# A change to a kernel

A Trainium2 kernel in raw Bass. Each change is traced through the code before it is run; then its result is given, and at the end why.

## The kernel

This version passes the check below. Parts that the changes do not touch are left out, as marked.

~~~python
from contextlib import ExitStack
import concourse.bass as bass
from concourse import mybir
ALU = mybir.AluOpType
ACT = mybir.ActivationFunctionType
AX = mybir.AxisListType
F32 = mybir.dt.float32
BF16 = mybir.dt.bfloat16
I32 = mybir.dt.int32
U32 = mybir.dt.uint32
P = 128
EPS = 1e-5
CONV_B, BG_F, BG_I, FORGET, CONV_W, LN_G, LN_B, COND, CENT, SMALL = 0, 3, 6, 9, 12, 24, 32, 40, 42, 50
def ge(eng, sem, value):
    if isinstance(value, int) and value <= 0:
        return
    eng.wait_ge(sem, value)
def ge_apart(eng, sem, value, passed):
    ge(eng, sem, value)
    if not isinstance(value, int):
        eng.sem_inc(passed, 1)
def adaln_block_kernel(nc, x_d, WiT_d, WgT_d, WoT_d, small_d, w1_d, b1_d, w2_d, b2_d, wmod_d, out_d):
    B, T, D = x_d.shape
    HID = WgT_d.shape[0]
    E, _, F = w1_d.shape
    TC = 256
    NC = T // TC
    NJ = TC // P
    NI = B * NJ
    NT = B * T // P
    HH = HID - P
    FJ = F // P
    G = 3
    NP = NT + E - 1
    RING = 6
    HALF = RING // 2
    PAY = 2 * D + 4
    REG = B * T + P
    NM = 4 * G
    assert B == 2 and HH == 64 and D == P and T % TC == 0 and (NP - 3) % RING == 0
    ctx = ExitStack()
    with ctx:
        def sb(name, shape, dt=F32):
            return ctx.enter_context(nc.sbuf_tensor(name, shape, dt))
        def ps(name):
            return ctx.enter_context(nc.psum_tensor(name, [P, 512], F32))
        def sem(name):
            return ctx.enter_context(nc.semaphore(name))
        rows_d = nc.dram_tensor("rows_d", [E * REG + (E - 1) * P, PAY], F32, kind="Internal").ap()
# ... lines 50 to 57 left out
        small = sb("small", [P, SMALL])
        wmod = sb("wmod", [P, 6 * D])
        w1 = sb("w1", [P, E * F])
        b2B = sb("b2B", [P, E * D])
        ident = sb("ident", [P, P])
# ... lines 63 to 68 left out
        empty = sb("empty", [P, PAY])
# ... lines 70 to 85 left out
        gg = sb("gg", [P, G, T])
# ... lines 87 to 100 left out
        h2 = sb("h2", [P, NI, D])
        h2T = sb("h2T", [P, NI, P])
        pay = sb("pay", [P, 2, NI, PAY])
        am = sb("am", [P, NI])
        oh = sb("oh", [P, 2, NI, E])
        em = sb("em", [P, NI])
        O = sb("O", [P, B, NC * NJ, E], BF16)
        w2 = up[:, :, :].rearrange("p g t -> p (g t)")[:, 0:E * F]
        b1B = gg[:, :, :].rearrange("p g t -> p (g t)")[:, 0:E * F]
        base = sb("base", [P, E])
        place = sb("place", [P, NI * E])
        placef = sb("placef", [P, NI])
        placei = sb("placei", [P, 2, NI], U32)
        s8 = sb("s8", [P, 4, E])
        s8i = sb("s8i", [P, 2, E], I32)
        freei = sb("freei", [P, E], I32)
# ... lines 117 to 123 left out
        og = sb("og", [P, RING, D])
        gs = sb("gs", [P, 2, D])
        t1 = sb("t1", [P, 2, D])
        xT = sb("xT", [P, P])[:, :]
        ta = sb("ta", [P, 2])
        al = sb("al", [P, 2])
        hs = sb("hs", [P, F])[:, :]
        hTs = sb("hTs", [P, F])[:, :]
        psT = [ps("psT0"), ps("psT1")]
        psM = [ps(f"psM{g}") for g in range(G)]
        psA = ps("psA")
        psO = [ps("psO0"), ps("psO1")]
        psH, psHT, psY = psM[0], psM[1], [psO[0], psO[1]]
        s_small, s_wmod, s_wi, s_wg, s_wo = sem("small_in"), sem("wmod_in"), sem("wi_in"), sem("wg_in"), sem("wo_in")
        s_x = [sem(f"x{c}_in") for c in range(NC)]
        s_ew, s_out = sem("experts_in"), sem("out_written")
        s_id0, s_const, s_zero, s_iota = sem("ident_zeroed"), sem("ident"), sem("zeroed"), sem("iotas")
        s_cond, s_silu, s_siluB, s_mod, s_modev = sem("cond_tanh"), sem("silu"), sem("siluB"), sem("mod_mm"), sem("mod_copied")
        s_prep, s_dexp, s_decay, s_wog, s_wgd = sem("prep"), sem("decay_exp"), sem("decay"), sem("wo_gated"), sem("wg_diag")
# ... lines 143 to 149 left out
        s_v, s_xin, s_scan, s_carry, s_g = sem("gated_beta"), sem("rec_in"), sem("scan"), sem("carry"), sem("gelu_h")
# ... lines 151 to 154 left out
        s_rt, s_O, s_row = sem("route_steps"), sem("onehot"), [sem(f"rows_written{h}") for h in range(2)]
        s_dummy, s_free = sem("empty_pages_written"), sem("free_rows")
        s_tab, s_tabs = sem("table_steps"), sem("tables")
        s_passed = [sem(f"{e}_passed") for e in ("dve", "pool", "sp")]
        s_six = sem("scatter_index")
        s_gat = [sem(f"gathered{q}") for q in range(RING)]
        s_sct = [sem(f"scattered{q}") for q in range(RING)]
        s_pt, s_pxT, s_p1, s_ph, s_pht, s_phT, s_p2 = (sem("page_turned"), sem("page_xT"), sem("page_mm1"),
            sem("page_h"), sem("page_h_turned"), sem("page_hT"), sem("page_mm2"))
        s_al, s_t1 = [sem(f"page_alpha{h}") for h in range(2)], [sem(f"page_y{h}") for h in range(2)]
        s_ta, s_gs, s_t2, s_o = sem("page_tanh"), sem("page_gate"), sem("page_yg"), sem("page_out")
        def first_in(c):
            return 0 if c == 0 else NM * c - 6
        def first_gate(c):
            return first_in(c + 1) + 6 if c + 1 < NC else first_in(c) + NM
        def tm(s):
            return bass.ds(s * TC, TC)
        def table(eng, tab, k, n, top):
            return nc.values_load_multi_w_load_instructions(
                tab[0:1, bass.ds(k, n)], engines=[eng.engine], min_val=0, max_val=top,
                skip_runtime_bounds_check_because="the counts that the tables are made of add up to the tokens")[1]
        def experts(eng, k, n):
            return table(eng, eoi, k, n, E - 1)
        def bc(ap, n):
            return ap.unsqueeze(1).to_broadcast([P, n, ap.shape[-1]])
        block = ctx.enter_context(nc.Block())
        @block.sync
        def _(sp):
            sp.dma_start(small[:, :], small_d).then_inc(s_small, 16)
            sp.dma_start(wmod[:, :], wmod_d).then_inc(s_wmod, 16)
            def load_x(c):
                for b in range(B):
                    sp.dma_start(xs[:, c, b * NJ:(b + 1) * NJ, :],
                                 x_d[b, c * TC:(c + 1) * TC, :].rearrange("(j p) d -> p j d", p=P)).then_inc(s_x[c], 16)
            load_x(0)
            sp.dma_start(WiT[:, :], WiT_d).then_inc(s_wi, 16)
            sp.dma_start(WgA[:, :], WgT_d[0:P, :]).then_inc(s_wg, 16)
            for b in range(B):
                sp.dma_start(WgH[b * HH:(b + 1) * HH, :], WgT_d[P:HID, :]).then_inc(s_wg, 16)
            sp.dma_start(WoA[:, :], WoT_d[0:P, :]).then_inc(s_wo, 16)
            for b in range(B):
                sp.dma_start(WoH[b * HH:(b + 1) * HH, :], WoT_d[P:HID, :]).then_inc(s_wo, 16)
            for c in range(1, NC):
                load_x(c)
            sp.dma_start(w1[:, :].rearrange("d (e f) -> d e f", e=E), w1_d.rearrange("e d f -> d e f")).then_inc(s_ew, 16)
            sp.dma_start(b2B[:, :], b2_d.partition_broadcast(P)).then_inc(s_ew, 16)
            sp.wait_ge(s_iota, 2)
            for k in range(E - 1):
                sp.dma_start(rows_d[E * REG + k * P:E * REG + (k + 1) * P, :], empty[:, :]).then_inc(s_dummy, 16)
            sp.wait_ge(s_conv, 9 * NC)
            sp.dma_start(w2.rearrange("p (n d) -> p n d", d=D),
                         w2_d.rearrange("e (j p) d -> p (e j) d", p=P)).then_inc(s_ew, 16)
            sp.wait_ge(s_g, NC)
            sp.dma_start(b1B, b1_d.partition_broadcast(P)).then_inc(s_ew, 16)
            sp.wait_ge(s_free, 1)
            free = table(sp, freei, 0, E, E * REG - P)
            for e in range(E):
                sp.dma_start(rows_d[bass.ds(free[e], P), :], empty[:, :]).then_inc(s_dummy, 16)
            def fetch(k, q, row):
                sp.dma_start(pg[:, q, :], rows_d[bass.ds(row, P), :]).then_inc(s_gat[q], 16)
            sp.wait_ge(s_dummy, 16 * (2 * E - 1))
            for h in range(2):
                sp.wait_ge(s_row[h], 16 * NT // 2)
            sp.wait_ge(s_tabs, 2)
            starts = table(sp, rowi, 0, RING, E * REG + (E - 2) * P)
            for k in range(RING):
# ... lines 221 to 234 left out
        def _(pe):
            pe.wait_ge(s_wmod, 16)
            pe.wait_ge(s_silu, 2)
            for n in range(2):
                mm = pe.matmul(psA[:, 2 * n:2 * n + 2], wmod[:, n * D:(n + 1) * D], silu[:, :], start=True, stop=True)
            mm.then_inc(s_mod, 1)
            pe.wait_ge(s_siluB, B)
            for b in range(B):
                pe.matmul(psO[b][:, :], siluB[:, b, :], wmod[:, 2 * D:6 * D], start=True, stop=True).then_inc(s_mod, 1)
            def turn_x(c):
                for b in range(B):
                    ge(pe, s_h2T, 2 * (c - 5) + b + 1)
                    ge(pe, s_n1, NI * c + NJ * (b + 1))
                    for j in range(NJ):
                        mm = pe.transpose(psT[b][:, j * P:(j + 1) * P], n1[:, b * NJ + j, :], ident[:, :])
                    mm.then_inc(s_xt, 1)
            def project(n, parts):
                ge(pe, s_ev, n - G + 1)
                for out, lhsT, rhs, start, stop in parts:
                    mm = pe.matmul(out, lhsT, rhs, start=start, stop=stop, skip_group_check=True)
                mm.then_inc(s_mm, 1)
# ... lines 256 to 282 left out
            def project_out(c):
                ge(pe, s_g, c + 1)
                ge(pe, s_x1, 2 * c)
                for b in range(B):
                    half = slice(b * HH, (b + 1) * HH)
                    for j in range(NJ):
                        out = psO[b][:, j * D:(j + 1) * D]
                        pe.matmul(out, gh[:, b, j * P:(j + 1) * P], WoAg[:, b, :], start=True, stop=False)
                        mm = pe.matmul(out, gh[half, 2, j * P:(j + 1) * P], WoHg[half, :], start=False, stop=True)
                    mm.then_inc(s_op, 1)
            def turn_h2(c):
                for b in range(B):
                    ge(pe, s_h2, 2 * c + b + 1)
                    ge(pe, s_hT, 2 * min(c + 4, NC - 1) + b + 1)
                    for j in range(NJ):
                        mm = pe.transpose(psT[b][:, j * P:(j + 1) * P], h2[:, b * NJ + j, :], ident[:, :])
                    mm.then_inc(s_h2p, 1)
            def affinities(c):
                ge(pe, s_ar, c)
                ge(pe, s_place, 4 * (c - 1) + 2)
                for b in range(B):
                    ge(pe, s_h2T, 2 * c + b + 1)
                    for j in range(NJ):
                        i = b * NJ + j
                        mm = pe.matmul(psA[:, i * E:(i + 1) * E], h2T[:, i, :], small[:, CENT:CENT + E],
                                       start=True, stop=True)
                mm.then_inc(s_aff, 1)
            def ranks(c):
                ge(pe, s_O, 2 * c + 2)
                ge(pe, s_place, 4 * c)
                ge(pe, s_ar, c + 1)
                onehot = lambda i: O[:, i // NJ, c * NJ + i % NJ, :]
                for i in range(NI + 1):
                    out = psA[:, (NI + i) * E:(NI + i + 1) * E]
                    for n in range(i):
                        mm = pe.matmul(out, ones[:, :], onehot(n), start=(n == 0), stop=(n == NI - 1))
                    if i < NI:
                        mm = pe.matmul(out, below[:, :], onehot(i), start=(i == 0), stop=True)
                mm.then_inc(s_rank, 1)
            pe.wait_ge(s_const, 1)
            for s in range(-2, NC + 3):
                if 0 <= s + 1 < NC:
                    if s < 0:
                        pe.wait_ge(s_wi, 16)
                    project_in(s + 1)
                if s >= 3:
                    affinities(s - 3)
# ... lines 330 to 340 left out
                        pe.wait_ge(s_wog, 3)
                    project_out(s - 1)
                if s + 2 < NC:
                    turn_x(s + 2)
                if 0 <= s - 2 < NC:
                    turn_h2(s - 2)
            def turn_page(k, q, lap):
                pe.wait_ge(s_gat[q], 16 * (lap + 1))
                ge(pe, s_pxT, k)
                pe.transpose(psT[0][:, 0:P], pg[:, q, 0:D], ident[:, :]).then_inc(s_pt, 1)
            def up_page(k, e):
                pe.wait_ge(s_pxT, k + 1)
                ge(pe, s_ph, k)
                pe.matmul(psH[:, :], xT, w1[:, bass.ds(e * F, F)], start=True, stop=True).then_inc(s_p1, 1)
            def turn_h(k):
                pe.wait_ge(s_ph, k + 1)
                ge(pe, s_phT, k)
                for j in range(FJ):
                    mm = pe.transpose(psHT[:, j * P:(j + 1) * P], hs[:, j * P:(j + 1) * P], ident[:, :])
                mm.then_inc(s_pht, 1)
            def down_page(k, q, lap, e):
                pe.wait_ge(s_phT, k + 1)
                ge(pe, s_t1[q % 2], HALF * lap + q // 2)
                for j in range(FJ):
                    mm = pe.matmul(psY[q % 2][:, 0:D], hTs[:, j * P:(j + 1) * P], w2[:, bass.ds(e * F + j * D, D)],
                                   start=(j == 0), stop=(j == FJ - 1))
                mm.then_inc(s_p2, 1)
            pe.wait_ge(s_tabs, 1)
            pe.wait_ge(s_ew, 64)
            turn_page(0, 0, 0)
            es = experts(pe, 0, RING + 1)
            up_page(0, es[0])
            turn_page(1, 1, 0)
            def page(k, q, lap, es):
                turn_h(k)
                if not isinstance(k, int) or k + 1 < NP:
                    up_page(k + 1, es[q + 1])
                if not isinstance(k, int) or k + 2 < NP:
                    turn_page(k + 2, (q + 2) % RING, lap + (q + 2) // RING)
                down_page(k, q, lap, es[q])
            for k in range(RING):
                page(k, k, 0, es)
            with pe.Fori(1, NP // RING) as lap:
                es = experts(pe, lap * RING, RING + 1)
                for q in range(RING):
                    page(lap * RING + q, q, lap, es)
            es = experts(pe, NP // RING * RING, NP % RING)
            for k in range(NP // RING * RING, NP):
                page(k, k % RING, k // RING, es)
        @block.scalar
        def _(act):
            act.wait_ge(s_small, 16)
            act.activation(silu[:, :], small[:, COND:COND + B], ACT.Tanh, scale=0.5).then_inc(s_cond, 1)
            act.wait_ge(s_prep, 3)
            act.activation(decay[:, 1, :], decay[:, 0, :], ACT.Exp).then_inc(s_dexp, 1)
            def scale_hT(c):
                for b in range(B):
                    ge(act, s_xt, 2 * c + b + 1)
                    if c:
                        ge(act, s_mm, first_in(c - 1) + 6)
                    act.activation(hT[:, b, :], psT[b][:, 0:TC], ACT.Identity, bias=modT[:, b:b + 1],
                                   scale=modT[:, 2 + b:3 + b]).then_inc(s_hT, 1)
            def read_in(c):
                for g in range(G):
                    ge(act, s_mm, first_in(c) + g + 1)
                    act.activation(up[:, g, bass.ds(c * TC + 3, TC)], psM[g][:, 0:TC], ACT.Copy).then_inc(s_up, 1)
                    if g == 0:
                        ge(act, s_xin, c - 2)
                    act.activation(uc[:, c % 3, g, :], psM[g][:, 0:TC], ACT.Identity,
                                   bias=small[:, CONV_B + g:CONV_B + g + 1],
                                   scale=small[:, CONV_W + 9 + g:CONV_W + 10 + g]).then_inc(s_ev, 1)
                for g in range(G):
                    ge(act, s_mm, first_in(c) + 3 + g + 1)
                    act.activation(gg[:, g, tm(c)], psM[g][:, 0:TC], ACT.Gelu).then_inc(s_ev, 1)
            def read_gates(c):
                for k in range(6, 12):
                    g = k % 3
                    ge(act, s_mm, first_gate(c) + k - 5)
                    if k == 9:
                        ge(act, s_v, c)
                    act.activation((tf if k < 9 else ti)[:, g, :], psM[k % G][:, 0:TC], ACT.Tanh,
                                   bias=bgh[:, k - 6:k - 5], scale=0.5).then_inc(s_ev, 1)
            def alpha(c):
                ge(act, s_scan, 3 * c)
                for g in range(G):
                    ge(act, s_ev, first_gate(c) + 1 + g)
                    act.activation(av[:, g, :], tf[:, g, :], ACT.Exp, bias=decay[:, 4, g:g + 1],
                                   scale=decay[:, 4, g:g + 1]).then_inc(s_a, 1)
                ge(act, s_a, 3 * c + 3)
                act.activation(tf[:, :, :], av[:, :, :], ACT.Square).then_inc(s_sq, 1)
            def beta(c):
                ge(act, s_y, c + 1)
                act.activation(bt[:, :, :], bt[:, :, :], ACT.Sqrt, bias=epsc[:, :]).then_inc(s_beta, 1)
            def copy_h2T(c):
                for b in range(B):
                    ge(act, s_h2p, 2 * c + b + 1)
                    ge(act, s_aff, c)
                    act.activation(h2T[:, b * NJ:(b + 1) * NJ, :].rearrange("p j t -> p (j t)"), psT[b][:, 0:TC],
                                   ACT.Copy).then_inc(s_h2T, 1)
# ... lines 440 to 456 left out
                if 0 <= s < NC:
                    beta(s)
                if s >= 2:
                    copy_h2T(s - 2)
            def scale_page(k, e):
                act.wait_ge(s_pt, k + 1)
                ge(act, s_p1, k)
                act.activation(xT, psT[0][:, 0:P], ACT.Identity, bias=small[:, bass.ds(LN_B + e, 1)],
                               scale=small[:, bass.ds(LN_G + e, 1)]).then_inc(s_pxT, 1)
            def page(k, q, lap, es):
                act.wait_ge(s_pht, k + 1)
                ge(act, s_p2, k)
                act.activation(hTs, psHT[:, :], ACT.Relu).then_inc(s_phT, 1)
                if not isinstance(k, int) or k + 2 < NP:
                    scale_page(k + 2, es[q + 2])
                act.wait_ge(s_gat[q], 16 * (lap + 1))
                ge(act, s_al[q % 2], HALF * lap + q // 2)
                act.activation(ta[:, q % 2:q % 2 + 1], pg[:, q, 2 * D:2 * D + 1], ACT.Tanh, scale=0.5).then_inc(s_ta, 1)
            act.wait_ge(s_tabs, 1)
            es = experts(act, 0, RING + 2)
            scale_page(0, es[0])
            scale_page(1, es[1])
            for k in range(RING):
                page(k, k, 0, es)
            with act.Fori(1, NP // RING) as lap:
# ... lines 482 to 488 left out
        def _(dve):
            v = dve
            steps = [0]
            def prep(ins):
                ins.then_inc(s_prep, 1)
                steps[0] += 1
                v.wait_ge(s_prep, steps[0])
# ... lines 496 to 514 left out
            def ln_stats(n, c, tile):
                for i in range(NI):
                    v.bn_stats(st[:, n, i, :], tile(i)).then_inc(s_st[n], 1)
                ge_apart(v, s_st[n], NI * c + NI, s_passed[0])
                for i in range(NI):
                    v.bn_aggr(mv[:, n, i, :], st[:, n, i, :]).then_inc(s_mv[n], 1)
            def ln_out(n, c, tile, out, done):
                ge(v, s_rs[n], c + 1)
                for i in range(NI):
                    v.tensor_scalar(out(i), tile(i), mv[:, n, i, 0:1], rs[:, n, i:i + 1], ALU.subtract,
                                    ALU.mult).then_inc(done, 1)
# ... lines 526 to 535 left out
            def residual(c):
                for b in range(B):
                    ge(v, s_op, 2 * c + b + 1)
                    xb = xs[:, c, b * NJ:(b + 1) * NJ, :].rearrange("p j d -> p (j d)")
                    v.tensor_tensor(xb, xb, psO[b][:, 0:NJ * D], ALU.add).then_inc(s_x1, 1)
                v.wait_ge(s_x1, 2 * c + 2)
            def modulated(c):
                ge(v, s_h2p, 2 * c)
                ge(v, s_rm, 2 * c)
                ge(v, s_xn, NI * c)
                ln_out(1, c, lambda i: xs[:, c, i, :], lambda i: h2[:, i, :], s_n2)
            def shift(c):
                for b in range(B):
                    ge(v, s_h2m, 2 * c + b + 1)
                    hb = h2[:, b * NJ:(b + 1) * NJ, :]
                    v.tensor_tensor(hb, hb, bc(sbB[:, b, :], NJ), ALU.add).then_inc(s_h2, 1)
                v.wait_ge(s_h2, 2 * c + 2)
            def rows(c):
                ge(v, s_row[c % 2], 16 * NI * (c // 2))
                ln_out(2, c, lambda i: h2[:, i, :], lambda i: pay[:, c % 2, i, 0:D], s_xn)
                for b in range(B):
                    ge(v, s_rm, 2 * c + b + 1)
                    rb = pay[:, c % 2, b * NJ:(b + 1) * NJ, D:2 * D]
                    v.tensor_tensor(rb, rb, xs[:, c, b * NJ:(b + 1) * NJ, :], ALU.add).then_inc(s_r, 1)
            def gate_input(c):
                ge(v, s_beta, c + 1)
                v.scalar_tensor_tensor(out=vx[:, :, :], in0=ti[:, :, :], scalar=1.0, in1=bt[:, :, :],
                                       op0=ALU.add, op1=ALU.mult).then_inc(s_v, 1)
# ... lines 564 to 576 left out
                v.tensor_copy(hc[:, :], hh[:, :, TC - 1]).then_inc(s_carry, 1)
            def route(c):
                ge(v, s_aff, c + 1)
                aff = psA[:, 0:NI * E].rearrange("p (i e) -> p i e", e=E)
                v.tensor_reduce(am[:, :], aff, AX.X, ALU.max).then_inc(s_am, 1)
                ge(v, s_am, c + 1)
                v.tensor_copy(pay[:, c % 2, :, 2 * D], am[:, :]).then_inc(s_rt, 1)
                v.tensor_tensor(oh[:, 0, :, :], aff, am[:, :].unsqueeze(2).to_broadcast([P, NI, E]),
                                ALU.is_equal).then_inc(s_ar, 1)
                ge(v, s_ar, c + 1)
                v.tensor_tensor(oh[:, 1, :, :], oh[:, 0, :, :], bc(iotaE[:, :], NI), ALU.mult).then_inc(s_rt, 1)
                ge(v, s_rt, 3 * c + 2)
                v.tensor_reduce(em[:, :], oh[:, 1, :, :], AX.X, ALU.min).then_inc(s_rt, 1)
                ge(v, s_rt, 3 * c + 3)
                for b in range(B):
                    v.tensor_tensor(O[:, b, bass.ds(c * NJ, NJ), :], bc(iotaE[:, :], NJ),
                                    em[:, b * NJ:(b + 1) * NJ].unsqueeze(2).to_broadcast([P, NJ, E]),
                                    ALU.is_equal).then_inc(s_O, 1)
            def gates_of_modulation():
                for b in range(B):
                    v.wait_ge(s_mod, 2 + b)
                    prep(v.tensor_copy(gaB[:, b, :], psO[b][:, 0:D]))
                    prep(v.tensor_copy(sbB[:, b, :], psO[b][:, D:2 * D]))
                    prep(v.tensor_scalar(cbB[:, b, :], psO[b][:, 2 * D:3 * D], 1.0, None, ALU.add))
                    v.tensor_copy(gbB[:, b, :], psO[b][:, 3 * D:4 * D]).then_inc(s_modev, 1)
                v.wait_ge(s_modev, 2 + B)
                for gate in (gaB, gbB):
                    prep(v.tensor_scalar(mtmp[:, 0, :, :], gate[:, :, :], -1.0, None, ALU.mult))
                    prep(v.tensor_tensor(mtmp[:, 0, :, :], mtmp[:, 0, :, :], gate[:, :, :], ALU.max))
                    prep(v.tensor_scalar(mtmp[:, 0, :, :], mtmp[:, 0, :, :], 0.25, None, ALU.max))
                    prep(v.tensor_scalar(mtmp[:, 1, :, :], gate[:, :, :], 0.0, 2.0, ALU.is_ge, ALU.mult))
                    prep(v.scalar_tensor_tensor(out=gate[:, :, :], in0=mtmp[:, 1, :, :], scalar=-1.0,
                                                in1=mtmp[:, 0, :, :], op0=ALU.add, op1=ALU.mult))
                prep(v.tensor_tensor(gbdiff[:, :], gbB[:, 1, :], gbB[:, 0, :], ALU.subtract))
                v.wait_ge(s_wo, 48)
                v.scalar_tensor_tensor(out=WoAg[:, :, :], in0=gaB[:, :, :], scalar=0.5, in1=bc(WoA[:, :], B),
                                       op0=ALU.mult, op1=ALU.mult).then_inc(s_wog, 1)
                for b in range(B):
                    half = slice(b * HH, (b + 1) * HH)
                    v.scalar_tensor_tensor(out=WoHg[half, :], in0=WoH[half, :], scalar=0.5, in1=gaB[half, b, :],
                                           op0=ALU.mult, op1=ALU.mult).then_inc(s_wog, 1)
            def decays():
                v.wait_ge(s_wg, 48)
                v.wait_ge(s_zero, 1)
                for n in range(2):
                    o = HID * n + P
                    for b in range(B):
                        half = slice(b * HH, (b + 1) * HH)
                        v.tensor_copy(WgD[half, n, half], WgH[half, o:o + HH]).then_inc(s_wgd, 1)
                v.wait_ge(s_dexp, 1)
                z, s, s2, acc = decay[:, 1, :], decay[:, 0, :], decay[:, 2, :], decay[:, 4, :]
                prep(v.tensor_scalar(s2, z, 2.0, None, ALU.add))
                prep(v.reciprocal(s2, s2))
                prep(v.tensor_tensor(s, z, s2, ALU.mult))
                prep(v.tensor_tensor(s2, s, s, ALU.mult))
                prep(v.tensor_scalar(acc, s2, 1.0 / 17, 1.0 / 15, ALU.mult, ALU.add))
                done = 0
                for n in (13, 11, 9, 7, 5, 3, 1):
                    v.tensor_tensor(acc, acc, s2, ALU.mult).then_inc(s_decay, 1)
                    done += 1
                    v.wait_ge(s_decay, done)
                    prep(v.tensor_scalar(acc, acc, 1.0 / n, None, ALU.add))
                prep(v.tensor_tensor(acc, acc, s, ALU.mult))
                v.scalar_tensor_tensor(out=acc, in0=acc, scalar=-8.0, in1=decay[:, 3, :], op0=ALU.mult,
                                       op1=ALU.add).then_inc(s_decay, 1)
            def places(c):
                ge(v, s_rank, c + 1)
                by_e = lambda a: a.rearrange("p (i e) -> p i e", e=E)
                v.tensor_tensor(by_e(place[:, :]), by_e(psA[:, NI * E:2 * NI * E]), bc(base[:, :], NI),
                                ALU.add).then_inc(s_place, 1)
                v.wait_ge(s_place, 4 * c + 1)
                v.tensor_tensor(base[:, :], base[:, :], psA[:, 2 * NI * E:(2 * NI + 1) * E], ALU.add).then_inc(s_place, 1)
                by_t = place[:, :].rearrange("p (b j e) -> p b j e", b=B, e=E)
                v.tensor_tensor(by_t, by_t, O[:, :, bass.ds(c * NJ, NJ), :], ALU.mult).then_inc(s_place, 1)
                v.wait_ge(s_place, 4 * c + 3)
                v.tensor_reduce(placef[:, :], by_e(place[:, :]), AX.X, ALU.add).then_inc(s_place, 1)
                v.wait_ge(s_place, 4 * c + 4)
                ge(v, s_row[c % 2], 16 * NI * (c // 2))
                v.tensor_copy(placei[:, c % 2, :], placef[:, :]).then_inc(s_dest, 1)
            for s in range(-2, NC + 3):
                ahead = lambda i: xs[:, s + 2, i, :]
                if 0 <= s - 1 < NC:
                    gate_input(s - 1)
                if 0 <= s - 2 < NC:
                    modulated(s - 2)
                if s + 2 < NC:
# ... lines 663 to 683 left out
                if 0 <= s - 2 < NC:
                    rows(s - 2)
                if s == -2:
                    decays()
                if s == 0:
                    gates_of_modulation()
            tb = [0]
            def tab(ins):
                ins.then_inc(s_tab, 1)
                tb[0] += 1
                v.wait_ge(s_tab, tb[0])
            v.tensor_copy(freei[:, :], base[:, :]).then_inc(s_free, 1)
            pages, pend, wide = (s8[:, n, :] for n in range(3))
            tab(v.tensor_scalar(s8i[:, 0, :], base[:, :], float(P - 1), None, ALU.add))
# ... lines 698 to 705 left out
            tab(v.tensor_reduce(eof[:, 0, :], ends[:, :, :], AX.X, ALU.add))
            v.tensor_scalar(eoi[:, :], eof[:, 0, :], float(E - 1), None, ALU.min).then_inc(s_tabs, 1)
            tab(v.tensor_scalar(wide, pages, -float(P), float(REG), ALU.mult, ALU.add))
            tab(v.tensor_tensor(endw[:, :, :], ends[:, :, :], wide.unsqueeze(1).to_broadcast([P, NP, E]), ALU.mult))
            tab(v.tensor_reduce(eof[:, 1, :], endw[:, :, :], AX.X, ALU.add))
            v.scalar_tensor_tensor(out=rowi[:, :], in0=iotaP[:, :], scalar=float(P), in1=eof[:, 1, :], op0=ALU.mult,
                                   op1=ALU.add).then_inc(s_tabs, 1)
            def bias_h(k, e):
                v.wait_ge(s_p1, k + 1)
                ge(v, s_pht, k)
                v.tensor_tensor(hs, psH[:, :], b1B[:, bass.ds(e * F, F)], ALU.add).then_inc(s_ph, 1)
            def page(k, q, lap, es):
                if not isinstance(k, int) or k + 1 < NP:
                    bias_h(k + 1, es[q + 1])
                two = q % 2
                v.wait_ge(s_gat[q], 16 * (lap + 1))
                v.scalar_tensor_tensor(out=gs[:, two, :], in0=gbdiff[:, :], scalar=pg[:, q, 2 * D + 2:2 * D + 3],
                                       in1=gbB[:, 0, :], op0=ALU.mult, op1=ALU.add).then_inc(s_gs, 1)
                v.wait_ge(s_ta, k + 1)
                v.tensor_scalar(al[:, two:two + 1], ta[:, two:two + 1], 1.0, 0.5, ALU.add, ALU.mult).then_inc(s_al[two], 1)
                e = es[q]
                v.wait_ge(s_p2, k + 1)
                v.tensor_tensor(t1[:, two, :], psY[two][:, 0:D], b2B[:, bass.ds(e * D, D)], ALU.add).then_inc(s_t1[two], 1)
                v.wait_ge(s_t1[two], HALF * lap + q // 2 + 1)
                v.wait_ge(s_gs, k + 1)
                v.wait_ge(s_al[two], HALF * lap + q // 2 + 1)
                v.scalar_tensor_tensor(out=t1[:, two, :], in0=t1[:, two, :], scalar=al[:, two:two + 1],
                                       in1=gs[:, two, :], op0=ALU.mult, op1=ALU.mult).then_inc(s_t2, 1)
                v.wait_ge(s_t2, k + 1)
                ge(v, s_sct[q], 16 * lap)
                v.tensor_tensor(og[:, q, :], t1[:, two, :], pg[:, q, D:2 * D], ALU.add).then_inc(s_o, 1)
            v.wait_ge(s_tabs, 1)
            v.wait_ge(s_ew, 64)
            es = experts(v, 0, RING + 1)
            bias_h(0, es[0])
            for k in range(RING):
                page(k, k, 0, es)
            with v.Fori(1, NP // RING) as lap:
                es = experts(v, lap * RING, RING + 1)
                for q in range(RING):
                    page(lap * RING + q, q, lap, es)
# ... lines 747 to 750 left out
        def _(pool):
            g = pool
            g.memset(ident[:, :], 0.0).then_inc(s_id0, 1)
            g.memset(below[:, :], 1.0)
            g.memset(up[:, :, 0:3], 0.0)
# ... lines 756 to 761 left out
            g.affine_select(out=ident[:, :], in_=ident[:, :], compare_op=ALU.not_equal, fill=1.0, base=0,
                            pattern=[[-1, P]], channel_multiplier=1).then_inc(s_const, 1)
            def rstd(n, c):
                ge_apart(g, s_mv[n], NI * c + NI, s_passed[1])
                g.tensor_scalar(ve[:, n, :], mv[:, n, :, 1], EPS, None, ALU.add).then_inc(s_ve[n], 1)
                ge(g, s_ve[n], c + 1)
                g.tensor_tensor(rs[:, n, :], ve[:, n, :], mhalf[:, :], ALU.pow).then_inc(s_rs[n], 1)
            def modulate(c):
                for b in range(B):
                    ge(g, s_n2, NI * c + NJ * (b + 1))
                    hb = h2[:, b * NJ:(b + 1) * NJ, :]
                    g.tensor_tensor(hb, hb, bc(cbB[:, b, :], NJ), ALU.mult).then_inc(s_h2m, 1)
            def gate_h2(c):
                ge(g, s_row[c % 2], 16 * NI * (c // 2))
                rstd(2, c)
                for b in range(B):
                    ge(g, s_h2, 2 * c + b + 1)
                    g.tensor_tensor(pay[:, c % 2, b * NJ:(b + 1) * NJ, D:2 * D], h2[:, b * NJ:(b + 1) * NJ, :],
                                    bc(gbB[:, b, :], NJ), ALU.mult).then_inc(s_rm, 1)
                    g.iota(pay[:, c % 2, b * NJ:(b + 1) * NJ, 2 * D + 1], pattern=[[P, NJ]], base=b * T + c * TC,
                           channel_multiplier=1, allow_small_or_imprecise_dtypes=True).then_inc(s_ids, 1)
            def dispatch(c, tiles):
                ge(g, s_ids, 2 * c + 2)
                ge(g, s_xn, NI * c + NI)
                ge(g, s_r, 2 * c + 2)
                ge(g, s_rt, 3 * c + 1)
                ge(g, s_dest, c + 1)
                for i in tiles:
                    g.indirect_dma_start(out=rows_d, out_offset=bass.IndirectOffsetOnAxis(
                        ap=placei[:, c % 2, i:i + 1], axis=0), in_=pay[:, c % 2, i, :], in_offset=None).then_inc(s_row[c % 2], 16)
            def one_less_square(c):
                ge(g, s_sq, c + 1)
                ge(g, s_v, c)
                g.tensor_scalar(bt[:, :, :], tf[:, :, :], -1.0, 1.0, ALU.mult, ALU.add).then_inc(s_y, 1)
            def rec_input(c):
                ge(g, s_v, c + 1)
                g.tensor_tensor(vx[:, :, :], vx[:, :, :], uc[:, c % 3, :, :], ALU.mult).then_inc(s_xin, 1)
            def gated(c):
                ge(g, s_scan, 3 * c + 3)
                ge(g, s_op, 2 * c)
                g.tensor_tensor(gh[:, :, :], gg[:, :, tm(c)], hh[:, :, :], ALU.mult).then_inc(s_g, 1)
            rstd(0, 0)
            g.wait_ge(s_zero, 1)
# ... lines 805 to 810 left out
            g.memset(empty[:, 2 * D + 2:PAY], 0.0)
            g.memset(empty[:, 2 * D + 1:2 * D + 2], float(2 * B * T))
            g.iota(iotaE[:, :], pattern=[[1, E]], base=-E, channel_multiplier=0, allow_small_or_imprecise_dtypes=True)
            g.iota(iotaP[:, :], pattern=[[1, NP]], base=0, channel_multiplier=0, allow_small_or_imprecise_dtypes=True)
            g.iota(base[:, :], pattern=[[REG, E]], base=0, channel_multiplier=0, allow_small_or_imprecise_dtypes=True)
            g.memset(onesf[:, :], 1.0).then_inc(s_iota, 1)
            for s in range(-1, NC + 4):
                if 0 <= s - 1 < NC:
                    rec_input(s - 1)
                if 0 <= s - 2 < NC:
                    modulate(s - 2)
                if s + 2 < NC:
                    rstd(0, s + 2)
                if s >= 4:
                    dispatch(s - 4, range(0, NI // 2))
                if 0 <= s - 1 < NC:
                    gated(s - 1)
                if s >= 4:
                    dispatch(s - 4, range(NI // 2, NI))
                if 0 <= s < NC:
                    one_less_square(s)
                if 0 <= s - 2 < NC:
                    gate_h2(s - 2)
                if 0 <= s - 1 < NC:
                    rstd(1, s - 1)
            def scatter(k, q, lap):
                ge_apart(g, s_gat[q], 16 * (lap + 1), s_passed[1])
                ge_apart(g, s_sct[q], 16 * lap, s_passed[1])
                g.tensor_copy(six[:, q:q + 1], pg[:, q, 2 * D + 1:2 * D + 2]).then_inc(s_six, 1)
                g.wait_ge(s_six, k + 1)
                ge_apart(g, s_o, k + 1, s_passed[1])
                g.indirect_dma_start(out=out_d, out_offset=bass.IndirectOffsetOnAxis(ap=six[:, q:q + 1], axis=0),
                                     in_=og[:, q, :], in_offset=None, bounds_check=B * T - 1,
                                     oob_is_err=False).then_inc(s_sct[q], 16)
            for k in range(RING):
                scatter(k, k, 0)
            with g.Fori(1, NP // RING) as lap:
                for q in range(RING):
                    scatter(lap * RING + q, q, lap)
            for k in range(NP // RING * RING, NP):
                scatter(k, k % RING, k // RING)
            for q in range(RING):
                g.wait_ge(s_sct[q], 16 * len(range(q, NP, RING)))
def kernel(**inputs):
    import numpy as _np
    import concourse.bacc as _bacc
    from concourse.bass_utils import run_bass_kernel_spmd as _run
    a = {n: _np.asarray(v) for n, v in inputs.items()}
    def groups(v):
        return _np.stack([v[:P], v[:P], _np.concatenate([v[P:], v[P:]])], axis=1)
    H = a["L0_attn_Wg"].shape[1]
    bg = a["L0_attn_bg"]
    cw = a["L0_attn_conv_w"][:, 0, :]
    small = _np.concatenate(
        [groups(a["L0_attn_conv_b"]), groups(bg[:H]), groups(bg[H:]), groups(a["L0_attn_forget_base"])]
        + [groups(cw[:, k]) for k in range(cw.shape[1])]
        + [a["L0_ffn_ln_g"].T, a["L0_ffn_ln_b"].T, a["L0_c"].T, a["L0_ffn_centroids"].T], axis=1)
    arrays = {
        "x": a["L0_attn_x"], "WiT": a["L0_attn_Wi"].T, "WgT": a["L0_attn_Wg"].T, "WoT": a["L0_attn_Wo"].T,
        "small": small, "w1": a["L0_ffn_w1"], "b1": a["L0_ffn_b1"].reshape(-1), "w2": a["L0_ffn_w2"],
        "b2": a["L0_ffn_b2"].reshape(-1), "wmod": a["L0_wmod"],
    }
    nc = _bacc.Bacc("TRN2", target_bir_lowering=False, num_devices=1)
    arrays = {f"in_{n}": _np.ascontiguousarray(v) for n, v in arrays.items()}
    args = [nc.dram_tensor(n, v.shape, mybir.dt.from_np(v.dtype), kind="ExternalInput").ap() for n, v in arrays.items()]
    shape = a["L0_attn_x"].shape
    out = nc.dram_tensor("out", (shape[0] * shape[1], shape[2]), F32, kind="ExternalOutput").ap()
    adaln_block_kernel(nc, *args, out)
    r = _run(nc, [arrays], core_ids=[0])
    return r.results[0]["out"].reshape(shape)
~~~

## The check

Each version is built for the chip and then run in the instruction-level simulator with its race detector on. The run must end, and the outputs must be finite and agree with the reference within bounds. A version can fail by a data race, a semaphore race, a deadlock, NaN or inf, wrong values, a read of memory that it has not written, or a refusal by the build. The simulator fills memory that was never written with NaN and refuses most reads of bytes that still belong to an earlier tile. The race detector takes semaphore waits and drains, with what follows from them, as order. Queue order serves between TensorE's matmuls and transposes, except in the row-tile case below; on another engine it does not order a compute instruction's write after an earlier compute instruction's read, whatever the distance. It also counts as data races, when nothing orders them, two engines on one PSUM bank and 32-partition quadrant, reads included; two matmuls from different row tiles of one tiling mode into one bank and quadrant; and two Pool instructions in which different Q7 cores both read or both write the same 16 partitions, the cores being counted from each operand's start partition. A wait on an engine's compute instruction covers its earlier compute instructions. Most reads of SBUF or PSUM bytes last written under another tensor's name are refused, padding included.

## Change 1, to the kernel above

~~~diff
--- before.py
+++ after.py
@@ -10,7 +10,7 @@
 U32 = mybir.dt.uint32
 P = 128
 EPS = 1e-5
-CONV_B, BG_F, BG_I, FORGET, CONV_W, LN_G, LN_B, COND, CENT, SMALL = 0, 3, 6, 9, 12, 24, 32, 40, 42, 50
+CONV_B, BG_F, BG_I, FORGET, CONV_W, LN_G, LN_B, COND, CENT, B1, SMALL = 0, 3, 6, 9, 12, 24, 32, 40, 42, 50, 82
 def ge(eng, sem, value):
     if isinstance(value, int) and value <= 0:
         return
@@ -19,7 +19,7 @@
     ge(eng, sem, value)
     if not isinstance(value, int):
         eng.sem_inc(passed, 1)
-def adaln_block_kernel(nc, x_d, WiT_d, WgT_d, WoT_d, small_d, w1_d, b1_d, w2_d, b2_d, wmod_d, out_d):
+def adaln_block_kernel(nc, x_d, WiT_d, WgT_d, WoT_d, small_d, w1_d, w2_d, b2_d, wmod_d, out_d):
     B, T, D = x_d.shape
     HID = WgT_d.shape[0]
     E, _, F = w1_d.shape
@@ -106,7 +106,6 @@
         em = sb("em", [P, NI])
         O = sb("O", [P, B, NC * NJ, E], BF16)
         w2 = up[:, :, :].rearrange("p g t -> p (g t)")[:, 0:E * F]
-        b1B = gg[:, :, :].rearrange("p g t -> p (g t)")[:, 0:E * F]
         base = sb("base", [P, E])
         place = sb("place", [P, NI * E])
         placef = sb("placef", [P, NI])
@@ -127,13 +126,13 @@
         xT = sb("xT", [P, P])[:, :]
         ta = sb("ta", [P, 2])
         al = sb("al", [P, 2])
-        hs = sb("hs", [P, F])[:, :]
-        hTs = sb("hTs", [P, F])[:, :]
+        w1c = sb("w1c", [P, 2, F])
+        hTs = sb("hTs", [P, 2, F])
         psT = [ps("psT0"), ps("psT1")]
         psM = [ps(f"psM{g}") for g in range(G)]
         psA = ps("psA")
         psO = [ps("psO0"), ps("psO1")]
-        psH, psHT, psY = psM[0], psM[1], [psO[0], psO[1]]
+        psH, psY = [[psM[0], psM[1]], [psM[2], psA]], [psO[0], psO[1]]
         s_small, s_wmod, s_wi, s_wg, s_wo = sem("small_in"), sem("wmod_in"), sem("wi_in"), sem("wg_in"), sem("wo_in")
         s_x = [sem(f"x{c}_in") for c in range(NC)]
         s_ew, s_out = sem("experts_in"), sem("out_written")
@@ -159,8 +158,9 @@
         s_six = sem("scatter_index")
         s_gat = [sem(f"gathered{q}") for q in range(RING)]
         s_sct = [sem(f"scattered{q}") for q in range(RING)]
-        s_pt, s_pxT, s_p1, s_ph, s_pht, s_phT, s_p2 = (sem("page_turned"), sem("page_xT"), sem("page_mm1"),
-            sem("page_h"), sem("page_h_turned"), sem("page_hT"), sem("page_mm2"))
+        s_pt, s_pxT, s_p1, s_w1c, s_p2 = (sem("page_turned"), sem("page_xT"), sem("page_mm1"), sem("page_w1"),
+            sem("page_mm2"))
+        s_h = [sem("page_h_act"), sem("page_h_dve")]
         s_al, s_t1 = [sem(f"page_alpha{h}") for h in range(2)], [sem(f"page_y{h}") for h in range(2)]
         s_ta, s_gs, s_t2, s_o = sem("page_tanh"), sem("page_gate"), sem("page_yg"), sem("page_out")
         def first_in(c):
@@ -204,11 +204,9 @@
             sp.wait_ge(s_conv, 9 * NC)
             sp.dma_start(w2.rearrange("p (n d) -> p n d", d=D),
                          w2_d.rearrange("e (j p) d -> p (e j) d", p=P)).then_inc(s_ew, 16)
-            sp.wait_ge(s_g, NC)
-            sp.dma_start(b1B, b1_d.partition_broadcast(P)).then_inc(s_ew, 16)
             sp.wait_ge(s_free, 1)
-            free = table(sp, freei, 0, E, E * REG - P)
-            for e in range(E):
+            free = table(sp, freei, 0, E // 2, E * REG - P)
+            for e in range(E // 2):
                 sp.dma_start(rows_d[bass.ds(free[e], P), :], empty[:, :]).then_inc(s_dummy, 16)
             def fetch(k, q, row):
                 sp.dma_start(pg[:, q, :], rows_d[bass.ds(row, P), :]).then_inc(s_gat[q], 16)
@@ -320,7 +318,7 @@
                         mm = pe.matmul(out, below[:, :], onehot(i), start=(i == 0), stop=True)
                 mm.then_inc(s_rank, 1)
             pe.wait_ge(s_const, 1)
-            for s in range(-2, NC + 3):
+            for s in range(-2, NC + 1):
                 if 0 <= s + 1 < NC:
                     if s < 0:
                         pe.wait_ge(s_wi, 16)
@@ -344,44 +342,48 @@
                     turn_x(s + 2)
                 if 0 <= s - 2 < NC:
                     turn_h2(s - 2)
+            affinities(NC - 2)
+            ranks(NC - 2)
+            turn_h2(NC - 1)
+            affinities(NC - 1)
+            ranks(NC - 1)
             def turn_page(k, q, lap):
                 pe.wait_ge(s_gat[q], 16 * (lap + 1))
                 ge(pe, s_pxT, k)
                 pe.transpose(psT[0][:, 0:P], pg[:, q, 0:D], ident[:, :]).then_inc(s_pt, 1)
-            def up_page(k, e):
+            def up_page(k, q):
                 pe.wait_ge(s_pxT, k + 1)
-                ge(pe, s_ph, k)
-                pe.matmul(psH[:, :], xT, w1[:, bass.ds(e * F, F)], start=True, stop=True).then_inc(s_p1, 1)
-            def turn_h(k):
-                pe.wait_ge(s_ph, k + 1)
-                ge(pe, s_phT, k)
-                for j in range(FJ):
-                    mm = pe.transpose(psHT[:, j * P:(j + 1) * P], hs[:, j * P:(j + 1) * P], ident[:, :])
-                mm.then_inc(s_pht, 1)
+                pe.wait_ge(s_w1c, k + 1)
+                for half in range(2):
+                    for j in range(FJ // 2):
+                        f = (half * FJ // 2 + j) * P
+                        mm = pe.matmul(psH[q % 2][half][:, j * P:(j + 1) * P], w1c[:, q % 2, f:f + P], xT, start=True,
+                                       stop=True)
+                    mm.then_inc(s_p1, 1)
             def down_page(k, q, lap, e):
-                pe.wait_ge(s_phT, k + 1)
                 ge(pe, s_t1[q % 2], HALF * lap + q // 2)
                 for j in range(FJ):
-                    mm = pe.matmul(psY[q % 2][:, 0:D], hTs[:, j * P:(j + 1) * P], w2[:, bass.ds(e * F + j * D, D)],
-                                   start=(j == 0), stop=(j == FJ - 1))
+                    if j % (FJ // 2) == 0:
+                        pe.wait_ge(s_h[2 * j // FJ], k + 1)
+                    mm = pe.matmul(psY[q % 2][:, 0:D], hTs[:, q % 2, j * P:(j + 1) * P],
+                                   w2[:, bass.ds(e * F + j * D, D)], start=(j == 0), stop=(j == FJ - 1))
                 mm.then_inc(s_p2, 1)
-            pe.wait_ge(s_tabs, 1)
-            pe.wait_ge(s_ew, 64)
             turn_page(0, 0, 0)
-            es = experts(pe, 0, RING + 1)
-            up_page(0, es[0])
+            up_page(0, 0)
             turn_page(1, 1, 0)
             def page(k, q, lap, es):
-                turn_h(k)
                 if not isinstance(k, int) or k + 1 < NP:
-                    up_page(k + 1, es[q + 1])
+                    up_page(k + 1, q + 1)
                 if not isinstance(k, int) or k + 2 < NP:
                     turn_page(k + 2, (q + 2) % RING, lap + (q + 2) // RING)
                 down_page(k, q, lap, es[q])
+            pe.wait_ge(s_ew, 48)
+            pe.wait_ge(s_tabs, 1)
+            es = experts(pe, 0, RING)
             for k in range(RING):
                 page(k, k, 0, es)
             with pe.Fori(1, NP // RING) as lap:
-                es = experts(pe, lap * RING, RING + 1)
+                es = experts(pe, lap * RING, RING)
                 for q in range(RING):
                     page(lap * RING + q, q, lap, es)
             es = experts(pe, NP // RING * RING, NP % RING)
@@ -460,18 +462,25 @@
                     copy_h2T(s - 2)
             def scale_page(k, e):
                 act.wait_ge(s_pt, k + 1)
-                ge(act, s_p1, k)
+                ge(act, s_p1, 2 * k)
                 act.activation(xT, psT[0][:, 0:P], ACT.Identity, bias=small[:, bass.ds(LN_B + e, 1)],
                                scale=small[:, bass.ds(LN_G + e, 1)]).then_inc(s_pxT, 1)
             def page(k, q, lap, es):
-                act.wait_ge(s_pht, k + 1)
-                ge(act, s_p2, k)
-                act.activation(hTs, psHT[:, :], ACT.Relu).then_inc(s_phT, 1)
+                act.wait_ge(s_p1, 2 * k + 1)
+                ge(act, s_p2, k - 1)
+                for j in range(FJ // 2):
+                    h = act.activation(hTs[:, q % 2, j * P:(j + 1) * P], psH[q % 2][0][:, j * P:(j + 1) * P], ACT.Relu,
+                                       bias=small[:, bass.ds(es[q] * FJ + (B1 + j), 1)])
+                h.then_inc(s_h[0], 1)
                 if not isinstance(k, int) or k + 2 < NP:
                     scale_page(k + 2, es[q + 2])
                 act.wait_ge(s_gat[q], 16 * (lap + 1))
                 ge(act, s_al[q % 2], HALF * lap + q // 2)
                 act.activation(ta[:, q % 2:q % 2 + 1], pg[:, q, 2 * D:2 * D + 1], ACT.Tanh, scale=0.5).then_inc(s_ta, 1)
+            act.wait_ge(s_free, 1)
+            free = table(act, freei, E // 2, E // 2, E * REG - P)
+            for e in range(E // 2):
+                act.dma_start(rows_d[bass.ds(free[e], P), :], empty[:, :]).then_inc(s_dummy, 16)
             act.wait_ge(s_tabs, 1)
             es = experts(act, 0, RING + 2)
             scale_page(0, es[0])
@@ -653,7 +662,7 @@
                 v.wait_ge(s_place, 4 * c + 4)
                 ge(v, s_row[c % 2], 16 * NI * (c // 2))
                 v.tensor_copy(placei[:, c % 2, :], placef[:, :]).then_inc(s_dest, 1)
-            for s in range(-2, NC + 3):
+            for s in range(-2, NC + 1):
                 ahead = lambda i: xs[:, s + 2, i, :]
                 if 0 <= s - 1 < NC:
                     gate_input(s - 1)
@@ -687,6 +696,14 @@
                     decays()
                 if s == 0:
                     gates_of_modulation()
+            modulated(NC - 1)
+            route(NC - 2)
+            shift(NC - 1)
+            ln_stats(2, NC - 1, lambda i: h2[:, i, :])
+            places(NC - 2)
+            route(NC - 1)
+            places(NC - 1)
+            rows(NC - 1)
             tb = [0]
             def tab(ins):
                 ins.then_inc(s_tab, 1)
@@ -710,13 +727,17 @@
             tab(v.tensor_reduce(eof[:, 1, :], endw[:, :, :], AX.X, ALU.add))
             v.scalar_tensor_tensor(out=rowi[:, :], in0=iotaP[:, :], scalar=float(P), in1=eof[:, 1, :], op0=ALU.mult,
                                    op1=ALU.add).then_inc(s_tabs, 1)
-            def bias_h(k, e):
-                v.wait_ge(s_p1, k + 1)
-                ge(v, s_pht, k)
-                v.tensor_tensor(hs, psH[:, :], b1B[:, bass.ds(e * F, F)], ALU.add).then_inc(s_ph, 1)
+            def relu_h(k, q, e):
+                v.wait_ge(s_p1, 2 * k + 2)
+                ge(v, s_p2, k - 1)
+                for j in range(FJ // 2, FJ):
+                    n = j - FJ // 2
+                    h = v.tensor_scalar(hTs[:, q % 2, j * P:(j + 1) * P], psH[q % 2][1][:, n * P:(n + 1) * P],
+                                        small[:, bass.ds(e * FJ + (B1 + j), 1)], 0.0, ALU.add, ALU.max)
+                h.then_inc(s_h[1], 1)
             def page(k, q, lap, es):
                 if not isinstance(k, int) or k + 1 < NP:
-                    bias_h(k + 1, es[q + 1])
+                    relu_h(k + 1, q + 1, es[q + 1])
                 two = q % 2
                 v.wait_ge(s_gat[q], 16 * (lap + 1))
                 v.scalar_tensor_tensor(out=gs[:, two, :], in0=gbdiff[:, :], scalar=pg[:, q, 2 * D + 2:2 * D + 3],
@@ -735,9 +756,9 @@
                 ge(v, s_sct[q], 16 * lap)
                 v.tensor_tensor(og[:, q, :], t1[:, two, :], pg[:, q, D:2 * D], ALU.add).then_inc(s_o, 1)
             v.wait_ge(s_tabs, 1)
-            v.wait_ge(s_ew, 64)
+            v.wait_ge(s_ew, 48)
             es = experts(v, 0, RING + 1)
-            bias_h(0, es[0])
+            relu_h(0, 0, es[0])
             for k in range(RING):
                 page(k, k, 0, es)
             with v.Fori(1, NP // RING) as lap:
@@ -814,7 +835,7 @@
             g.iota(iotaP[:, :], pattern=[[1, NP]], base=0, channel_multiplier=0, allow_small_or_imprecise_dtypes=True)
             g.iota(base[:, :], pattern=[[REG, E]], base=0, channel_multiplier=0, allow_small_or_imprecise_dtypes=True)
             g.memset(onesf[:, :], 1.0).then_inc(s_iota, 1)
-            for s in range(-1, NC + 4):
+            for s in range(-1, NC + 1):
                 if 0 <= s - 1 < NC:
                     rec_input(s - 1)
                 if 0 <= s - 2 < NC:
@@ -829,10 +850,17 @@
                     dispatch(s - 4, range(NI // 2, NI))
                 if 0 <= s < NC:
                     one_less_square(s)
+                if s == NC:
+                    rstd(1, s - 1)
                 if 0 <= s - 2 < NC:
                     gate_h2(s - 2)
-                if 0 <= s - 1 < NC:
+                if 0 <= s - 1 < NC and s < NC:
                     rstd(1, s - 1)
+            dispatch(NC - 3, range(NI))
+            modulate(NC - 1)
+            dispatch(NC - 2, range(NI))
+            gate_h2(NC - 1)
+            dispatch(NC - 1, range(NI))
             def scatter(k, q, lap):
                 ge_apart(g, s_gat[q], 16 * (lap + 1), s_passed[1])
                 ge_apart(g, s_sct[q], 16 * lap, s_passed[1])
@@ -842,13 +870,26 @@
                 g.indirect_dma_start(out=out_d, out_offset=bass.IndirectOffsetOnAxis(ap=six[:, q:q + 1], axis=0),
                                      in_=og[:, q, :], in_offset=None, bounds_check=B * T - 1,
                                      oob_is_err=False).then_inc(s_sct[q], 16)
+            def copy_w1(k, q, e):
+                ge_apart(g, s_p1, 2 * k - 2, s_passed[1])
+                g.tensor_copy(w1c[:, q % 2, :], w1[:, bass.ds(e * F, F)]).then_inc(s_w1c, 1)
+            def page(k, q, lap, es):
+                if not isinstance(k, int) or k + 2 < NP:
+                    copy_w1(k + 2, q, es[q + 2])
+                scatter(k, q, lap)
+            g.wait_ge(s_tabs, 1)
+            es = experts(g, 0, RING + 2)
+            for k in range(2):
+                copy_w1(k, k, es[k])
             for k in range(RING):
-                scatter(k, k, 0)
+                page(k, k, 0, es)
             with g.Fori(1, NP // RING) as lap:
+                es = experts(g, lap * RING, RING + 2)
                 for q in range(RING):
-                    scatter(lap * RING + q, q, lap)
+                    page(lap * RING + q, q, lap, es)
+            es = experts(g, NP // RING * RING, NP % RING)
             for k in range(NP // RING * RING, NP):
-                scatter(k, k % RING, k // RING)
+                page(k, k % RING, k // RING, es)
             for q in range(RING):
                 g.wait_ge(s_sct[q], 16 * len(range(q, NP, RING)))
 def kernel(**inputs):
@@ -864,10 +905,10 @@
     small = _np.concatenate(
         [groups(a["L0_attn_conv_b"]), groups(bg[:H]), groups(bg[H:]), groups(a["L0_attn_forget_base"])]
         + [groups(cw[:, k]) for k in range(cw.shape[1])]
-        + [a["L0_ffn_ln_g"].T, a["L0_ffn_ln_b"].T, a["L0_c"].T, a["L0_ffn_centroids"].T], axis=1)
+        + [a["L0_ffn_ln_g"].T, a["L0_ffn_ln_b"].T, a["L0_c"].T, a["L0_ffn_centroids"].T, a["L0_ffn_b1"].reshape(-1, P).T], axis=1)
     arrays = {
         "x": a["L0_attn_x"], "WiT": a["L0_attn_Wi"].T, "WgT": a["L0_attn_Wg"].T, "WoT": a["L0_attn_Wo"].T,
-        "small": small, "w1": a["L0_ffn_w1"], "b1": a["L0_ffn_b1"].reshape(-1), "w2": a["L0_ffn_w2"],
+        "small": small, "w1": a["L0_ffn_w1"], "w2": a["L0_ffn_w2"],
         "b2": a["L0_ffn_b2"].reshape(-1), "wmod": a["L0_wmod"],
     }
     nc = _bacc.Bacc("TRN2", target_bir_lowering=False, num_devices=1)
~~~

### Trace

1. Hunks in order.
- Constants: `B1`=50 and `SMALL`=82. Argument `b1_d` and the alias `b1B` go.
- Buffers: `hs` goes; `w1c` [P,2,F] comes; `hTs` becomes [P,2,F]. `psH` = [[psM0, psM1],[psM2, psA]].
- Semaphores: `s_w1c` and `s_h[2]` replace `s_ph`, `s_pht`, `s_phT`.
- SP: the b1 load goes; half of the empty pages move to the ACT queue.
- PE: the loop ends at s=NC with an explicit tail; `up_page` yields h transposed; `down_page` waits on `s_h`.
- ACT: `page` reads half of psH with a bias, and ACT issues E/2 page DMAs.
- DVE: loop shortened with a tail; `relu_h` reads the other half; `s_ew` threshold 64 to 48.
- Pool: loop shortened with a tail; `copy_w1` copies w1 into w1c.
- Host: b1 columns are appended to `small`.

2. Sizes. D=128 and HID=192. The 32 added columns equal E*FJ, so with E=8 (50-42) F is 512 and FJ=4. T is not printed. T=2048 is used as a sample: NC=8, NI=4, NT=32, NP=39, and (39-3)%6=0 holds. The race questions below are put in terms of NC or of this sample.

3. Is the transposed MLP right? `up_page` uses lhsT = w1c[:, f:f+128], f = (half*FJ//2+j)*P: 0, 128, then 256, 384. With rhs xT the output is [f, token]. The bias column is B1+e*4+j, and the host's `reshape(-1, P).T` puts b1[e, j*128+p] in column e*4+j. hTs then serves as lhsT against w2. Each matmul is its own start/stop group, so clearing bits in the bank loses no data. Values agree.

4. May page 2 overwrite psH[0]? PE order is page(0): up(1), turn(2), down(0); page(1): up(2). `down_page(0)` waits for both `s_h` to reach 1, so ACT and DVE have read psM0 and psM1. In the middle, up(k) follows down(k-2). At the lap edge q+1=6 has parity 0, matching the next q=0. For hTs, writers wait `s_p2` >= k-1, which is down(k-2) complete. The rotation is closed.

5. psA as a page bank: up_page(1) waits `s_w1c` >= 2; Pool gets there after `s_tabs` >= 1, which DVE raises after places(NC-1). The last psA reads of the routing are therefore ordered.

6. w1c reuse: `copy_w1(k)` waits `s_p1` >= 2k-2. For k=2 that is 2, both halves of page 0. Parity q%2 equals (k+2)%2. In the tail, k=36 loads page 38 with es[2] of three entries; 37 and 38 skip. Fine.

7. Who orders the read of w1 by Pool? w1 is written by SP's DMA with `.then_inc(s_ew, 16)`. Formerly PE read it after `pe.wait_ge(s_ew, 64)`. The reader is now `g.tensor_copy(w1c[:, q % 2, :], w1[:, bass.ds(e * F, F)])`, preceded by `g.wait_ge(s_tabs, 1)` and the value loads of eoi. For k=0 and 1 the `ge_apart` thresholds are -2 and 0, so nothing is waited.
Can `s_tabs` carry w1's arrival? DVE increments it on the eoi instruction, and DVE's own `v.wait_ge(s_ew, 48)` comes afterwards. PE's `pe.wait_ge(s_ew, 48)` follows `up_page(0, 0)`, downstream of this copy. ACT's printed code has no `s_ew` wait. The x loads precede w1 on SP, and the Trainium skill's DMA page says that completion is not FIFO per issuing engine and that the full increment of the completion semaphore is what shows landing. Among the printed lines nothing orders w1's write before Pool's read. The data would normally have arrived long before, so numbers may be right, but the accesses are unordered.

8. Tail progress. DVE modulated(NC-1) needs `s_rs[1]`=NC; Pool now runs rstd(1, NC-1) before gate_h2(NC-2) at s=NC. Pool then issues dispatch(NC-3), modulate(NC-1), dispatch(NC-2), gate_h2(NC-1). DVE shift(NC-1) gets `s_h2m` from modulate; places(NC-2) gives `s_dest` for dispatch(NC-2). PE affinities(NC-2) precedes turn_h2(NC-1), satisfying ACT's `ge(act, s_aff, c)`. No cycle appears; the stats and loop calls in left-out lines are not guessed at.

9. Buffer reuse of `pay` in the tail. Does route(7) still follow the reading of slot 1 by dispatch(5)? It writes `pay[:, c % 2, :, 2 * D]`, without any `s_row` wait of its own. In steady state the protecting wait can come from rows(c): `ge(v, s_row[c % 2], 16 * NI * (c // 2))`. The new tail reads `places(NC - 2)`, `route(NC - 1)`, `places(NC - 1)`, `rows(NC - 1)`. The waits for `s_row[1]` >= 192 on DVE, in places(7) and rows(7), both follow route(7). The last ones before route(7), rows(6) and places(6), are for `s_row[0]`.

10. Is there a path through another engine? route(7) waits `s_aff` 8, hence turn_h2(7), `s_h2`, `s_h2m`, Pool modulate(7). Pool issued dispatch(5) before modulate(7), but issuing does not show that the DMA has read its source. Pool's wait on `s_row[1]` is in gate_h2(7), after modulate(7), and nothing in route(7)'s ancestry needs gate_h2(7). So the max written by route(7) into column 2D is unordered with the DMA's source read of `pay[:, 1, i, :]`. This is a second data race, and earlier in the program.

11. Remaining places. `s_ew` totals 48 with three loads. `s_dummy` totals 7+4+4=15 increments of 16, matching SP's wait on 2E-1. `empty` is read by ACT's DMAs after `s_free`; DVE's own wait on `s_iota` is in left-out lines. The new operands are legal: Pool touches SBUF only, and VectorE takes one PSUM tensor with an SBUF pointer scalar.

12. Weighing. The page arithmetic and rotations hold. Two orders are missing: DVE's write of pay's alpha column against dispatch(NC-3)'s read, and Pool's read of w1 against its load. Neither depends on T. Left-out DVE lines could hide a wait for one of them, hardly for both. Neither needs wrong numbers to be reported. The forecast is a data race, most likely met first at route(NC-1) on `pay`, otherwise at the first `copy_w1`.

Verdict before the run: it fails with a data race (chance of passing: 5 in 100).

### Result

The version failed with a data race.

~~~text
RaceCondition: Single-core race (core 0)
WRITE(pay) without proper synchronization with prior op READ(pay) that updates rows_written1 to 144, but this WRITE only waited on rows_written1 >= 128. The prior op is SDMA packets on SWDGE queue 0 (qPoolDynamic) engines 0,1,2,3,4,5,6,7,8,9,10,11,12,13,14,15 (#20 on engine 0).
Prior Instruction I-4806 :  PL DMACopy out=[dt.float32@rows_d_set:[[260, 34688], [1, 260]]] in=[dt.float32@pay_set+1040:[[2080, 128], [1, 260]], dt.uint32@placei_set+4:[[8, 128], [1, 1]], R[Pool_last_index_4804]] queue=qPoolDynamic mode=Copy oob_is_err=True cce_op=AluOpType.bypass single_packet=False ant_dge_precooked=False  update:S[rows_written1]+=16
Current Instruction I-3731 : DVE TensorCopy wait:S[aff_max]>=8 out=[dt.float32@pay_set+1296:[[2080, 128], [260, 4]]] in=[dt.float32@am_set:[[4, 128], [1, 4]]]  update:S[route_steps]++1
~~~

## Trying a fix

Steps 9 and 10: the alpha copy I-3731, waiting only on `aff_max` >= 8, overwrites what `dispatch(5)` (I-4806, to 144) reads; `rows_written1` >= 128 is too low. `route` must wait for 192. Step 7's unordered w1 read needs Pool to wait for all 48 on `s_ew`.

~~~diff
--- before.py
+++ after.py
@@ -589,4 +589,5 @@
                 aff = psA[:, 0:NI * E].rearrange("p (i e) -> p i e", e=E)
                 v.tensor_reduce(am[:, :], aff, AX.X, ALU.max).then_inc(s_am, 1)
+                ge(v, s_row[c % 2], 16 * NI * (c // 2))
                 ge(v, s_am, c + 1)
                 v.tensor_copy(pay[:, c % 2, :, 2 * D], am[:, :]).then_inc(s_rt, 1)
@@ -878,4 +879,5 @@
                     copy_w1(k + 2, q, es[q + 2])
                 scatter(k, q, lap)
+            g.wait_ge(s_ew, 48)
             g.wait_ge(s_tabs, 1)
             es = experts(g, 0, RING + 2)
~~~

`route(7)` now waits for every read by `dispatch(5)`, which Pool issues before `modulate(7)` and which needs nothing from `route(7)`, so no cycle arises. Earlier routes likely follow `rows` with the same wait. The full 48 covers w1, b2 and w2, whose loads do not depend on Pool's page loop. The remaining risk is a page-loop race that the early stop hid, such as reuse of `pg` under the left-out fetch waits. Chance of passing: 82 in 100.

The patched version passed the check.

The run confirms that the two waits together pass; it was not run on a chip. The `pay` wait cures the reported fault at the write itself, and the change stays whole. The `s_ew` hunk was not tested alone, so it is not proven; it gives up overlap of the first `copy_w1` calls with the b2 and w2 loads, which share w1's semaphore. That earlier routes follow `rows` is guessed from left-out lines, as the forecast's "likely" says.

## Why change 1 failed

The deciding rule, from the Trainium skill's DMA page, is that the full completion increment shows that a DMA is done; issuing it does not. In the passing kernel `rows(s - 2)` took chunk 7 at s=9 and PE's `affinities(s - 3)` took it at s=10, so DVE's wait likely came first; the old `route` call is left out. A chip is exposed too: a late DMA could send chunk 7's affinity with chunk 5's row (not run).

The trace in hindsight. The forecast was right. Steps 9 and 10 decided it: they named the column, the slot, the two chunks and the wait that came too late, and the message shows exactly that pair.

The 128 in the message comes from DVE's last waits on `s_row[1]` before route(7), in `places(5)` and `rows(5)`: 16 * 4 * (5 // 2).

The sample T=2048 in step 2 is confirmed by 34688 = 8*4224+896. Step 7's unordered read of w1 is named by no message. The printed lines show no order for it, but left-out lines could, so it stays likely; the patched version adds `g.wait_ge(s_ew, 48)` before the first `copy_w1`. Steps 8, 11 and 12 left parts to left-out lines.

To carry over. When a software-pipelined loop's last trips are unrolled and reordered, list for each write to a double-buffered DMA source the completion wait that used to precede it, on that engine or through another, and recount whether its threshold for that chunk still comes before the write.
